# A change to a kernel

A Trainium2 kernel in Tile for eight cores. Each change is traced through the code before it is run; then its result is given, and at the end why.

## The reference

~~~python
import numpy as np
import jax
import jax.numpy as jnp
def _softmax(x, axis=-1):
    return jax.nn.softmax(x, axis=axis)
def _gelu(x):
    return jax.nn.gelu(x, approximate=True)
def _silu(x):
    return jax.nn.silu(x)
def _sigmoid(x):
    return jax.nn.sigmoid(x)
def _layernorm(x, axis=-1, eps=1e-05):
    m = jnp.mean(x, axis=axis, keepdims=True)
    v = jnp.var(x, axis=axis, keepdims=True)
    return (x - m) / jnp.sqrt(v + eps)
def _scatter_add(tgt, idx, src, axis=0):
    return tgt.at[idx].add(src)
def _segment_sum(src, seg, n):
    return jax.ops.segment_sum(src, seg, n)
kernel_name = 'mk_xattn_ffn_d1_seqx_r4_265f0b'
def setup_float32(seed: int=0):
    np.random.seed(seed)
    _w = jnp.asarray
    def _rec_inputs():
        import jax
        import jax.numpy as jnp
        _rk = jax.random.key(0)
        x = 7.22e-05 + 1 * jax.random.normal(jax.random.fold_in(_rk, 1), (8, 112, 512), jnp.float32)
        _lenS = 112 - jax.random.randint(jax.random.fold_in(_rk, 7), (8,), 0, max(1, 112 // 4) + 1, jnp.int32)
        _lenS2 = 375 - jax.random.randint(jax.random.fold_in(_rk, 8), (8,), 0, max(1, 375 // 4) + 1, jnp.int32)
        _ctx_512P = jax.random.normal(jax.random.fold_in(_rk, 11), (8, 16, 128), jnp.float32)
        _ctx_512c = jax.random.dirichlet(jax.random.fold_in(_rk, 511), 0.3 * jnp.ones((16,), jnp.float32), (8, 375))
        _ctx_512t = jnp.einsum('bsk,bkd->bsd', _ctx_512c, _ctx_512P)
        _ctx_512t = _ctx_512t * jax.lax.rsqrt(jnp.mean(jnp.square(_ctx_512t)) + 1e-12) * 0.953939
        ctx_512 = -0.000514642 + 1.00011 * (_ctx_512t + 0.3 * jax.random.normal(jax.random.fold_in(_rk, 611), (8, 375, 128), jnp.float32))
        return (x, ctx_512)
    x, ctx_512 = _rec_inputs()
    def _L0_xattn_setup():
        import jax, jax.numpy as jnp
        import numpy as np
        B, S, H, NH, L = (2, 512, 512, 16, 128)
        HD = H // NH
        key = jax.random.key(0)
        k1, k2, k3, k4, k5 = jax.random.split(key, 5)
        scale = 0.02
        return {'q': jax.random.normal(k1, (B, S, H), dtype=jnp.float32), 'latent_kv': jax.random.normal(k2, (B, S, L), dtype=jnp.float32), 'Wq': jax.random.normal(k3, (H, H), dtype=jnp.float32) * scale, 'Wkv_expand': jax.random.normal(k4, (2 * H, L), dtype=jnp.float32) * scale, 'Wout': jax.random.normal(k5, (H, H), dtype=jnp.float32) * scale}
    _L0_xattn_all = _L0_xattn_setup()
    _L0_xattn_in = {k: v for k, v in _L0_xattn_all.items() if k in ('Wq', 'Wkv_expand', 'Wout')}
    del _L0_xattn_all
    def _L0_ffn_setup():
        import jax, jax.numpy as jnp
        import numpy as np
        TOP_K = 2
        key = jax.random.key(0)
        ks = jax.random.split(key, 6)
        B, S, H, F, E = (1, 512, 512, 352, 8)
        Fs = 2 * F
        std = jnp.float32(0.02)
        return {'hidden_states': jax.random.normal(ks[0], (B, S, H), jnp.float32), 'gate_weight': jax.random.normal(ks[1], (E, H), jnp.float32) * std, 'gate_up_weights': jax.random.normal(ks[2], (E, 2 * F, H), jnp.float32) * std, 'down_weights': jax.random.normal(ks[3], (E, H, F), jnp.float32) * std, 'shared_gate_up': jax.random.normal(ks[4], (2 * Fs, H), jnp.float32) * std, 'shared_down': jax.random.normal(ks[5], (H, Fs), jnp.float32) * std}
    _L0_ffn_all = _L0_ffn_setup()
    _L0_ffn_in = {k: v for k, v in _L0_ffn_all.items() if k in ('gate_weight', 'gate_up_weights', 'down_weights', 'shared_gate_up', 'shared_down')}
    del _L0_ffn_all
    return {'x': x, 'ctx_512': ctx_512, 'L0_xattn_Wq': _L0_xattn_in['Wq'], 'L0_xattn_Wkv_expand': _L0_xattn_in['Wkv_expand'], 'L0_xattn_Wout': _L0_xattn_in['Wout'], 'L0_ffn_gate_weight': _L0_ffn_in['gate_weight'], 'L0_ffn_gate_up_weights': _L0_ffn_in['gate_up_weights'], 'L0_ffn_down_weights': _L0_ffn_in['down_weights'], 'L0_ffn_shared_gate_up': _L0_ffn_in['shared_gate_up'], 'L0_ffn_shared_down': _L0_ffn_in['shared_down']}
def reference_float32(x, ctx_512, L0_xattn_Wq, L0_xattn_Wkv_expand, L0_xattn_Wout, L0_ffn_gate_weight, L0_ffn_gate_up_weights, L0_ffn_down_weights, L0_ffn_shared_gate_up, L0_ffn_shared_down):
    import jax
    import jax.numpy as jnp
    def _L0_xattn_ref(q, latent_kv, Wq, Wkv_expand, Wout):
        import jax, jax.numpy as jnp
        import numpy as np
        B, S, H, NH, L = (2, 512, 512, 16, 128)
        HD = H // NH
        b, sq, _ = q.shape
        sk = latent_kv.shape[1]
        qp = q @ Wq.T
        kv = latent_kv @ Wkv_expand.T
        k, v = jnp.split(kv, 2, axis=-1)
        qh = qp.reshape(b, sq, NH, HD).transpose(0, 2, 1, 3)
        kh = k.reshape(b, sk, NH, HD).transpose(0, 2, 1, 3)
        vh = v.reshape(b, sk, NH, HD).transpose(0, 2, 1, 3)
        inv_sqrt_d = 1.0 / jnp.sqrt(jnp.float32(HD))
        scores = jnp.einsum('bhqd,bhkd->bhqk', qh, kh) * inv_sqrt_d
        causal = jnp.tril(jnp.ones((sq, sk), dtype=bool))
        scores = jnp.where(causal, scores, jnp.finfo(scores.dtype).min)
        attn = jax.nn.softmax(scores, axis=-1)
        out = jnp.einsum('bhqk,bhkd->bhqd', attn, vh)
        out = out.transpose(0, 2, 1, 3).reshape(b, sq, H)
        return out @ Wout.T
    def _L0_ffn_ref(hidden_states, gate_weight, gate_up_weights, down_weights, shared_gate_up, shared_down):
        import jax, jax.numpy as jnp
        import numpy as np
        TOP_K = 2
        B, S, H = hidden_states.shape
        E, twoF, _ = gate_up_weights.shape
        F = twoF // 2
        T = B * S
        x = hidden_states.reshape(T, H)
        logits = x @ gate_weight.T
        scores = jax.nn.softmax(logits, axis=-1)
        topk_w, topk_idx = jax.lax.top_k(scores, TOP_K)
        combine = jnp.zeros((T, E), x.dtype).at[jnp.arange(T)[:, None], topk_idx].add(topk_w)
        gu = jnp.einsum('th,efh->tef', x, gate_up_weights)
        act = jax.nn.silu(gu[..., :F]) * gu[..., F:]
        y = jnp.einsum('tef,te,ehf->th', act, combine, down_weights)
        Fs = shared_gate_up.shape[0] // 2
        sgu = x @ shared_gate_up.T
        sact = jax.nn.silu(sgu[:, :Fs]) * sgu[:, Fs:]
        y = y + sact @ shared_down.T
        return y.reshape(B, S, H)
    x = x + _L0_xattn_ref(_layernorm(x, axis=-1), ctx_512, L0_xattn_Wq, L0_xattn_Wkv_expand, L0_xattn_Wout)
    x = x + _L0_ffn_ref(_layernorm(x, axis=-1), L0_ffn_gate_weight, L0_ffn_gate_up_weights, L0_ffn_down_weights, L0_ffn_shared_gate_up, L0_ffn_shared_down)
    return x
_drawn_inputs = setup_float32
def setup_float32(seed=0):
    import zlib
    import numpy as np
    out = dict(_drawn_inputs(seed))
    spreads = {}
    factors = {'L0_xattn_Wq': 8.0,
     'L0_ffn_gate_weight': 5.505,
     'L0_ffn_gate_up_weights': 4.622,
     'L0_ffn_down_weights': 4.645,
     'L0_ffn_shared_gate_up': 3.661,
     'L0_ffn_shared_down': 3.662}
    for name, (base, spread) in spreads.items():
        noise = np.random.default_rng([zlib.crc32(name.encode()), seed]).standard_normal(out[name].shape)
        drawn = base * np.exp(spread * noise) if base else spread * noise
        out[name] = jnp.asarray(drawn.astype(out[name].dtype))
    for name, factor in factors.items():
        out[name] = (out[name] * factor).astype(out[name].dtype)
    return out
def setup_inputs():
    return {k: jnp.asarray(v).astype(jnp.bfloat16) for k, v in setup_float32(0).items()}
def reference(**inputs):
    out = reference_float32(**{k: v.astype(jnp.float32) for k, v in inputs.items()})
    return jax.tree.map(lambda v: v.astype(jnp.bfloat16), out)
~~~

## The kernel

This version passes the check below. Lines that stand in the diff are not repeated here, as marked.

~~~python
from concourse import mybir, bass
BF = mybir.dt.bfloat16
F32 = mybir.dt.float32
I32 = mybir.dt.int32
ACTF = mybir.ActivationFunctionType
ALU = mybir.AluOpType
AX = mybir.AxisListType
ET = mybir.EngineType
T = 112
H = 512
NH = 16
# ... lines 12 to 22 stand in the diff
NEG = -1e30
SCALE = 1.0 / (32.0 ** 0.5)
EPS = 1e-5
GROUPS = [list(range(8))]
ALL = ("core_a", "core_b", "hbm")
def input_shard_spec():
    return {
        "x": (ALL, None, None),
        "ctx_512": (ALL, None, None),
        "L0_ffn_gate_up_weights": (ALL, None, None),
        "L0_ffn_down_weights": (ALL, None, None),
        "L0_ffn_shared_gate_up": (ALL, None),
        "L0_ffn_shared_down": (None, ALL),
    }
def kernel(tc, ins, outs):
    nc = tc.nc
    out = outs[0]
    with tc.sbuf_pool(name="sb", bufs=1) as sb, tc.psum_pool(name="ps", bufs=1) as ps:
        _body(tc, nc, ins, out, sb, ps)
# ... lines 42 to 48 stand in the diff
        else:
            S.copy(o, i)
# ... lines 51 to 57 stand in the diff
    xn2 = sb.tile([T, H], BF, name="xn2")
# ... lines 59 to 70 stand in the diff
                        posm[:].unsqueeze(2).to_broadcast([T, E, CAP]), ALU.is_equal)
        return pm
    def fill(pm, snd):
        for k in range(4):
            d = bank(name="d")
            PE.matmul(d[:, 0:E * CAP], lhsT=xn2[:, k * 128:(k + 1) * 128], rhs=flat(pm[:]), start=True, stop=True)
            cast("sv"[k % 2], snd[:, :, k * CAP:(k + 1) * CAP],
                 d[:, 0:E * CAP].rearrange("p (a b) -> p a b", a=E))
    def pw_of(pm):
        pw = sb.tile([T, NT, E, SL], BF, name="pw", tag="pw", bufs=1)
        V.tensor_tensor(pw[:].rearrange("p t e a -> p e t a"), pm[:].rearrange("p e (t a) -> p e t a", t=NT),
                        comb[:].unsqueeze(2).unsqueeze(3).to_broadcast([T, E, NT, SL]), ALU.mult)
        return pw
# ... lines 84 to 124 stand in the diff
                                             repeat="R p f -> S p R f")
        cc.wait_inc(sem, inc, acquire=[gat[:, hf]])
    def store(hf):
        nc.sync.dma_start(out=out[:, :, hf * 256:(hf + 1) * 256].rearrange("b t h -> t b h"), in_=gat[:, hf])
    with tc.manual_schedule(engines={ET.PE, ET.Activation, ET.DVE, ET.SP}):
        x = sb.tile([T, H], BF, name="x")
        nc.sync.dma_start(out=x[:], in_=ins["x"][0])
        wq = sb.tile([128, 4, H], BF, name="wq")
        nc.sync.dma_start(out=wq[:], in_=ins["L0_xattn_Wq"].rearrange("(a p) l -> p a l", p=128))
        ctx = sb.tile([T, L], BF, name="ctx")
        nc.sync.dma_start(out=ctx[:], in_=ins["ctx_512"][0, 0:T, :])
        wkv = sb.tile([128, 4, 2, L], BF, name="wkv")
        nc.sync.dma_start(out=wkv[:], in_=ins["L0_xattn_Wkv_expand"].rearrange("(a p b) l -> p a b l", p=128, b=2))
        sgu = sb.tile([88, 2, H], BF, name="sgu")
        nc.sync.dma_start(out=sgu[:], in_=ins["L0_ffn_shared_gate_up"].rearrange("(a p) l -> p a l", p=88))
        sdn = sb.tile([128, 4, 88], BF, name="sdn")
        nc.sync.dma_start(out=sdn[:], in_=ins["L0_ffn_shared_down"].rearrange("(p a) l -> p a l", a=4))
        gw = sb.tile([E, H], BF, name="gw")
        nc.sync.dma_start(out=gw[:], in_=ins["L0_ffn_gate_weight"][:, :])
        wo = sb.tile([128, 4, H], BF, name="wo")
        nc.sync.dma_start(out=wo[:], in_=ins["L0_xattn_Wout"].rearrange("(a p) l -> p a l", p=128))
        wgu = sb.tile([128, 2, 3, H], BF, name="wgu")
        gu_in = ins["L0_ffn_gate_up_weights"][0].rearrange("(g f) h -> g f h", g=2)
        for g in range(2):
            nc.sync.dma_start(out=wgu[:, g, 0:2, :], in_=gu_in[g, 0:256, :].rearrange("(t p) h -> p t h", p=128))
        nc.sync.dma_start(out=wgu[0:96, :, 2, :], in_=gu_in[:, 256:352, :].rearrange("g p h -> p g h"))
        wdn = sb.tile([128, 4, F], BF, name="wdn")
        nc.sync.dma_start(out=wdn[:], in_=ins["L0_ffn_down_weights"][0].rearrange("(a p) l -> p a l", p=128))
        S.preload_act_table_set("natural_log_exp_and_others")
        G.memset(ident[:], 1.0)
        G.affine_select(out=ident[:], in_=ident[:], pattern=[[-1, 128]], compare_op=ALU.is_equal,
                        fill=0.0, base=0, channel_multiplier=1)
        epst = sb.tile([128, 1], F32, name="epst")
        G.memset(epst[:], EPS)
        mS = sb.tile([T, T], BF, name="mS")
        G.memset(mS[:], 0.0)
        G.affine_select(out=mS[:], in_=mS[:], pattern=[[-1, T]], compare_op=ALU.is_ge,
                        fill=NEG, base=0, channel_multiplier=1)
        vv = sb.tile([T, NH, 33], BF, name="vv")
        G.memset(vv[:, :, 32:33], 1.0)
        mT = sb.tile([T, T], BF, name="mT")
        G.memset(mT[:], 0.0)
        G.affine_select(out=mT[:], in_=mT[:], pattern=[[1, T]], compare_op=ALU.is_ge,
                        fill=NEG, base=0, channel_multiplier=-1)
        shw = sb.tile([128, 1216], BF, name="shw")
        G.memset(shw[:, 704:1216], 0.0)
        ones = sb.tile([T, 128], BF, name="ones")
        G.memset(ones[:], 1.0)
        up = sb.tile([T, T], BF, name="up")
# ... lines 174 to 189 stand in the diff
        mv1 = sb.tile([T, 2], F32, name="mv1")
        V.bn_aggr(mv1[:], st1[:])
        ln1 = sb.tile([T, 1], F32, name="ln1")
        S.activation(ln1[:], mv1[:, 1:2], ACTF.Ln, bias=epst[0:T, :])
        rs1 = sb.tile([T, 1], F32, name="rs1")
        S.activation(rs1[:], ln1[:], ACTF.Exp, scale=-0.5)
        xn = sb.tile([T, H], BF, name="xn")
        V.tensor_scalar(xn[:], x[:], mv1[:, 0:1], rs1[:], ALU.subtract, ALU.mult)
        tx = bank(BF, "tx")
        for k in range(4):
            PE.transpose(tx[:, k * T:(k + 1) * T], x[:, k * 128:(k + 1) * 128], ident[0:T, 0:T])
        xT = sb.tile([128, 4, T], BF, name="xT")
# ... lines 202 to 243 stand in the diff
                PE.matmul(qps[:, c * T:(c + 1) * T], lhsT=wqT[:, k, c].rearrange("p j d -> p (j d)"), rhs=xnT[:, k, :],
                          start=(k == 0 and c == 0), stop=(k == 3), skip_group_check=True)
        kps = bank(name="kps")
        for c in range(4):
            PE.matmul(kps[:, c * T:(c + 1) * T],
                      lhsT=wkT[:, c].rearrange("l j d b -> l (j d b)"),
                      rhs=ctxT[:], start=True, stop=True)
        qT = sb.tile([128, 4, T], BF, name="qT")
# ... lines 252 to 270 stand in the diff
        G.tensor_copy(ghl[:, 0, :], gcf[:])
        G.tensor_tensor(ghl[:, 1, :], gcf[:], ghl[:, 0, :], ALU.subtract)
        with tc.collective(replica_groups=GROUPS, shared_outs=[shT[:], rcv[:], yr[:], gat[:]], sems=6) as cc:
            inc = cc.remote_dma_broadcast_einops(shT[:], shw[:], remote_sem=cc.sems[0], repeat="R p f -> S p R f")
            cc.wait_inc(cc.sems[0], inc, acquire=[shT[:]])
            mSb = mS[:].unsqueeze(1).to_broadcast([T, 4, T])
            mTb = mT[:].unsqueeze(1).to_broadcast([T, 4, T])
            nm = sb.tile([T, 4, 4], BF, name="nm")
            sms, sts = {}, {}
            def smask(j, d, m, name):
                s = bank(name=name)
                d[j] = s[0:T, 0:4 * T].rearrange("p (a b) -> p a b", a=4)
                PE.matmul(d[j], lhsT=ident[0:T, 0:T], rhs=m, start=True, stop=False)
            def smax(j):
                for c in range(4):
                    PE.matmul(sms[j][:, c, :], lhsT=qT[32 * j:32 * j + 32, c, :], rhs=kT[32 * j:32 * j + 32, c, :],
                              start=False, stop=(c == 3))
                V.tensor_reduce(nm[:, j, :], sms[j], axis=AX.X, op=ALU.max, negate=True)
            def strans(j):
                for c in range(4):
                    PE.matmul(sts[j][:, c, :], lhsT=kT[32 * j:32 * j + 32, c, :], rhs=qT[32 * j:32 * j + 32, c, :],
                              start=False, stop=False)
            pT = sb.tile([T, 4, 4, T], BF, name="pT")
            def sexp(j):
                sv = sts[j]
                for c in range(4):
                    PE.matmul(sv[:, c, :], lhsT=nm[:, j, c:c + 1].to_broadcast([T, T]), rhs=ident[0:T, 0:T],
# ... lines 298 to 310 stand in the diff
            def ot(j, eng):
                tob = bank(BF, "tob")
                PE.transpose(tob[:, 0:T], on[:, j].rearrange("q c d -> q (c d)"), ident[0:T, 0:T])
                cast(eng, oT[:, j, :], tob[:, 0:T])
            def wotm(p):
                tw = bank(BF, "two")
                for jj in range(2):
                    for a in range(4):
                        j = 2 * p + jj
                        PE.transpose(tw[:, jj * 512 + a * 128: jj * 512 + (a + 1) * 128],
                                     wo[:, a, j * 128:(j + 1) * 128], ident[:])
                return tw
            def woe(eng, j, tw):
                cast(eng, woT[:, j, :], tw[:, (j % 2) * 512:(j % 2) * 512 + 512])
            ovs = {}
            def avm(j):
                ovs[j] = bank(name="ob")[0:T, 0:132].rearrange("q (c d) -> q c d", c=4)
                for c in range(4):
                    PE.matmul(ovs[j][:, c, :], lhsT=pT[:, j, c, :], rhs=vv[:, 4 * j + c, :], start=True, stop=True)
            def avn(j):
                ov = ovs[j]
                V.reciprocal(rd_[:, j, :], ov[:, :, 32])
                V.tensor_tensor(on[:, j], ov[:, :, 0:32], rd_[:, j, :].unsqueeze(2).to_broadcast([T, 4, 32]), ALU.mult)
            for j in range(3):
                smask(j, sms, mSb, "s")
            smax(0)
            smax(1)
# ... lines 338 to 363 stand in the diff
                    PE.transpose(tg[:, k * 16 + i * 8: k * 16 + i * 8 + 8], ghl[:, i, k * 128:(k + 1) * 128],
# ... lines 365 to 379 stand in the diff
                    PE.matmul(gwo_ps[:, m * 16:m * 16 + 16], lhsT=wo[:, a, m * 128:(m + 1) * 128],
                              rhs=gT[:, a].rearrange("p i e -> p (i e)"), start=(a == 0), stop=(a == 3))
# ... lines 382 to 416 stand in the diff
            S.activation(ln2[:], mv2[:, 1:2], ACTF.Ln, bias=epst[0:T, :])
            rs2 = sb.tile([T, 1], F32, name="rs2")
# ... lines 419 to 433 stand in the diff
            fill(pm, snd)
            inc = cc.remote_dma_broadcast_einops(rcv[:], snd[:], remote_sem=cc.sems[1], rearrange="R p S f -> S p R f")
            cc.wait_inc(cc.sems[1], inc, acquire=[rcv[:]])
            nb = sb.tile([T, 1], F32, name="nb")
            V.tensor_scalar(nb[:], m8[:, 0:1], rs2[:], -1.0, ALU.mult, ALU.mult)
            ex = sb.tile([T, E], F32, name="ex")
            sm = sb.tile([T, 1], F32, name="sm")
            S.activation(ex[:], lg[:], ACTF.Exp, bias=nb[:], scale=rs2[:], accum_out=sm[:])
            S.preload_act_table_set("silu_and_others")
            t2 = bank(BF, "t2")
            for k in range(4):
# ... lines 445 to 452 stand in the diff
            pw = pw_of(pm)
            tds = []
            for t in range(3):
                tw = bank(BF, "twd")
                for a in range(4):
                    PE.transpose(tw[0:FT[t], a * 128:(a + 1) * 128], wdn[:, a, FO[t]:FO[t] + FT[t]], ident[:])
                cast("vsv"[t], wdT[0:FT[t], t, :], tw[0:FT[t], 0:512])
            sact = sb.tile([88, 8, T], BF, name="sact")
            for i2 in range(2):
                gb = bank(name="sg")
                ub = bank(name="su")
                for i in range(4):
                    ii = 4 * i2 + i
                    for b, s0 in ((gb, 0), (ub, 4)):
                        for k in range(4):
                            o = k * 176 + 88 * (ii % 2)
                            PE.matmul(b[0:88, i * T:(i + 1) * T], lhsT=shT[:, s0 + ii // 2, o:o + 88], rhs=xn2T[:, k, :],
                                      start=(k == 0), stop=(k == 3))
                sg = sb.tile([88, 4 * T], F32, name="ssg", bufs=2)
                S.activation(sg[:], gb[0:88, 0:4 * T], ACTF.Silu)
# ... lines 473 to 528 stand in the diff
~~~

## The check

Each version is built for the chip and then run in the instruction-level simulator with its race detector on. The run must end, and the outputs must be finite and agree with the reference within bounds. A version can fail by a data race, a semaphore race, a deadlock, NaN or inf, wrong values, a read of memory that it has not written, or a refusal by the build. The simulator fills memory that was never written with NaN and refuses most reads of bytes that still belong to an earlier tile. Tile gives a tile its slot at its first write; tiles of one tag take their slots in the order in which the code first writes them, while other ready work may be reordered; a deadlock over slots is found when the kernel is built. The race detector takes semaphore waits and drains, with what follows from them, as order. Queue order serves between TensorE's matmuls and transposes, except in the row-tile case below; on another engine it does not order a compute instruction's write after an earlier compute instruction's read, whatever the distance. It also counts as data races, when nothing orders them, two engines on one PSUM bank and 32-partition quadrant, reads included; two matmuls from different row tiles of one tiling mode into one bank and quadrant; and two Pool instructions in which different Q7 cores both read or both write the same 16 partitions, the cores being counted from each operand's start partition. A wait on an engine's compute instruction covers its earlier compute instructions. Most reads of SBUF or PSUM bytes last written under another tensor's name are refused, padding included.

## Change 1, to the kernel above

~~~diff
--- before.py
+++ after.py
@@ -12,11 +12,12 @@
 L = 128
 F = 352
 E = 8
-SL = 14
-NT = 4
+SL = 16
+NT = 3
 CAP = SL * NT
-HS = CAP // 2
-NS = E * HS
+ROUNDS = 3
+OFF = 256.0
+PARTS = ((0, 2), (2, 3))
 PAY = 4 * CAP + 2
 FT = (128, 128, 96)
 FO = (0, 128, 256)
@@ -42,7 +43,7 @@
 def _body(tc, nc, ins, out, sb, ps):
     V, S, G, PE = nc.vector, nc.scalar, nc.gpsimd, nc.tensor
     def bank(dt=F32, name="bk"):
-        return ps.tile([128, 512 if dt == F32 else 1024], dt, name=name, tag="bank", bufs=7)
+        return ps.tile([128, 512 if dt == F32 else 1024], dt, name=name, tag="bank", bufs=8)
     def cast(eng, o, i):
         if eng == "v":
             V.tensor_copy(o, i)
@@ -51,7 +52,7 @@
     def flat(ap):
         return ap.rearrange("p a b -> p (a b)")
     rcv = sb.tile([128, E, PAY], BF, name="rcv")
-    yr = sb.tile([T, NT, H], BF, name="yr")
+    yr = sb.tile([128, NT, H], BF, name="yr")
     shT = sb.tile([128, 8, 1216], BF, name="shT")
     res = sb.tile([T, H], BF, name="res")
     gat = sb.tile([T, 2, 8, H // 2], BF, name="gat")
@@ -59,12 +60,11 @@
     mask = sb.tile([T, E], BF, name="mask")
     posm = sb.tile([T, E], BF, name="posm")
     comb = sb.tile([T, E], BF, name="comb")
-    x1 = ps.tile([128, 512], F32, name="x1")
     fli = sb.tile([1, 1], I32, name="fli")
     wguT = sb.tile([128, 4, 2, F], BF, name="wguT")
     wdT = sb.tile([128, 3, H], BF, name="wdT")
     ident = sb.tile([128, 128], BF, name="ident")
-    iot = sb.tile([T, 2, CAP], BF, name="iot")
+    iot = sb.tile([T, ROUNDS, CAP], BF, name="iot")
     def slots(rd):
         pm = sb.tile([T, E, CAP], BF, name="pm", tag="pm", bufs=1)
         V.tensor_tensor(pm[:], iot[:, rd, :].unsqueeze(1).to_broadcast([T, E, CAP]),
@@ -84,41 +84,40 @@
     def pw_transposed(pw):
         tp = bank(BF, "tp")
         for t in range(NT):
-            PE.transpose(tp[0:T, t * T:(t + 1) * T], pw[:, t, :, :].rearrange("p e a -> p (e a)"), ident[0:T, 0:T])
-        pwT = sb.tile([T, NT, T], BF, name="pwT", tag="pwT", bufs=1)
-        cast("s", flat(pwT[:]), tp[0:T, 0:NT * T])
+            PE.transpose(tp[:, t * T:(t + 1) * T], pw[:, t, :, :].rearrange("p e a -> p (e a)"), ident[0:T, 0:T])
+        pwT = sb.tile([128, NT, T], BF, name="pwT", tag="pwT", bufs=1)
+        cast("s", flat(pwT[:]), tp[:, 0:NT * T])
         return pwT
     def expert(hf, f):
+        lo, hi = PARTS[hf]
+        ns = E * (hi - lo) * SL
         rv = rcv[:, :, 0:4 * CAP].rearrange("p r (k s) -> p r k s", k=4)
         gu = bank(name="gu")
         for g in range(2):
             for k in range(4):
-                PE.matmul(gu[0:FT[f], g * NS:(g + 1) * NS].rearrange("p (a b) -> p a b", a=E),
+                PE.matmul(gu[0:FT[f], g * ns:(g + 1) * ns].rearrange("p (a b) -> p a b", a=E),
                           lhsT=wguT[:, k, g, FO[f]:FO[f] + FT[f]],
-                          rhs=rv[:, :, k, hf * HS:(hf + 1) * HS], start=(k == 0), stop=(k == 3))
-        sg = sb.tile([128, NS], F32, name="esg", tag="esg", bufs=3)
-        S.activation(sg[0:FT[f], :], gu[0:FT[f], 0:NS], ACTF.Silu)
+                          rhs=rv[:, :, k, lo * SL:hi * SL], start=(k == 0), stop=(k == 3))
+        sg = sb.tile([128, 2 * E * SL], F32, name="esg", tag="esg", bufs=3)
+        S.activation(sg[0:FT[f], 0:ns], gu[0:FT[f], 0:ns], ACTF.Silu)
         ac = sb.tile([128, 2, E, SL], BF, name="eac", tag="eac", bufs=6)
-        V.tensor_tensor(ac[0:FT[f]].rearrange("p t r a -> p r t a"),
-                        sg[0:FT[f], :].rearrange("p (r t a) -> p r t a", r=E, t=2),
-                        gu[0:FT[f], NS:2 * NS].rearrange("p (r t a) -> p r t a", r=E, t=2), ALU.mult)
+        V.tensor_tensor(ac[0:FT[f], 0:hi - lo].rearrange("p t r a -> p r t a"),
+                        sg[0:FT[f], 0:ns].rearrange("p (r t a) -> p r t a", r=E, a=SL),
+                        gu[0:FT[f], ns:2 * ns].rearrange("p (r t a) -> p r t a", r=E, a=SL), ALU.mult)
         return ac
     def down(t, acts, ysb):
         y = bank(name="y")
         for f in range(3):
-            PE.matmul(y[0:T, :], lhsT=acts[f][0:FT[f], t % 2, :, :].rearrange("p r a -> p (r a)"),
+            PE.matmul(y[:, :], lhsT=acts[f][0:FT[f], t % 2, :, :].rearrange("p r a -> p (r a)"),
                       rhs=wdT[0:FT[f], f, :], start=(f == 0), stop=(f == 2))
-        if t % 2 == 0:
-            cast("s", ysb[:, t, :], y[0:T, :])
-        else:
-            cast("v", ysb[:, t, 0:256], y[0:T, 0:256])
-            cast("s", ysb[:, t, 256:512], y[0:T, 256:512])
+        cast("svs"[t], ysb[:, t, :], y[:, :])
     def send_y(cc, sem, hf, ysb):
-        inc = cc.remote_dma_broadcast_einops(yr[:, 2 * hf:2 * hf + 2, :], ysb[:, 2 * hf:2 * hf + 2, :],
-                                             remote_sem=sem, rearrange="R (S a) t f -> S (R a) t f", sizes={"S": 8})
-        cc.wait_inc(sem, inc, acquire=[yr[:, 2 * hf:2 * hf + 2, :]])
-    def combine(pwT, t, lo, hi, last):
-        PE.matmul(x1[0:T, lo:hi], lhsT=pwT[:, t, :], rhs=yr[:, t, lo:hi], start=False, stop=last,
+        lo, hi = PARTS[hf]
+        inc = cc.remote_dma_broadcast_einops(yr[:, lo:hi, :], ysb[:, lo:hi, :], remote_sem=sem,
+                                             rearrange="R (S a) t f -> S (R a) t f", sizes={"S": 8})
+        cc.wait_inc(sem, inc, acquire=[yr[:, lo:hi, :]])
+    def combine(x1, pwT, t, hh, last):
+        PE.matmul(x1[hh], lhsT=pwT[:, t, :], rhs=yr[:, t, hh * 256:(hh + 1) * 256], start=False, stop=last,
                   skip_group_check=True)
     def gather(cc, sem, hf):
         inc = cc.remote_dma_broadcast_einops(gat[:, hf], res[:, hf * 256:(hf + 1) * 256], remote_sem=sem,
@@ -174,16 +173,17 @@
         G.memset(up[:], 1.0)
         G.affine_select(out=up[:], in_=up[:], pattern=[[1, T]], compare_op=ALU.is_gt,
                         fill=0.0, base=0, channel_multiplier=-1)
-        for rd in range(2):
-            G.iota(iot[:, rd, :], pattern=[[1, CAP]], base=-128 + rd * CAP, channel_multiplier=0,
+        for rd in range(ROUNDS):
+            G.iota(iot[:, rd, :], pattern=[[1, CAP]], base=-int(OFF) + rd * CAP, channel_multiplier=0,
                    allow_small_or_imprecise_dtypes=True)
         snd = sb.tile([128, E, PAY], BF, name="snd")
         G.memset(snd[:, :, 4 * CAP:PAY], 0.0)
         zz = sb.tile([128, 512], BF, name="zz")
         V.memset(zz[:], 0.0)
+        wm = bank(name="wm")
         def warm(n):
             for i in range(n):
-                PE.matmul(x1[:, :], lhsT=zz[:, 0:128], rhs=zz[:], start=True, stop=True)
+                PE.matmul(wm[:, :], lhsT=zz[:, 0:128], rhs=zz[:], start=True, stop=True)
         warm(4)
         st1 = sb.tile([T, 6], F32, name="st1")
         V.bn_stats(st1[:], x[:])
@@ -202,42 +202,44 @@
         cast("s", flat(xT[:]), tx[:, 0:4 * T])
         warm(2)
         wqT = sb.tile([128, 4, 4, 4, 32], BF, name="wqT")
-        def wqt(kk):
+        def wqt(k):
             tw = bank(BF, "tw")
-            for j in range(2):
-                for a in range(4):
-                    PE.transpose(tw[:, j * 512 + a * 128: j * 512 + (a + 1) * 128],
-                                 wq[:, a, (2 * kk + j) * 128:(2 * kk + j + 1) * 128], ident[:])
-            for j in range(2):
-                cast("vs"[j], wqT[:, 2 * kk + j].rearrange("p c j d -> p j c d"),
-                     tw[:, j * 512:(j + 1) * 512].rearrange("p (j c d) -> p j c d", j=4, c=4))
+            for a in range(4):
+                PE.transpose(tw[:, a * 128:(a + 1) * 128], wq[:, a, k * 128:(k + 1) * 128], ident[:])
+            cast("vs"[k % 2], wqT[:, k].rearrange("p c j d -> p j c d"),
+                 tw[:, 0:512].rearrange("p (j c d) -> p j c d", j=4, c=4))
         wqt(0)
+        wqt(1)
         txn = bank(BF, "txn")
         for k in range(4):
             PE.transpose(txn[:, k * T:(k + 1) * T], xn[:, k * 128:(k + 1) * 128], ident[0:T, 0:T])
+        xnT = sb.tile([128, 4, T], BF, name="xnT")
+        cast("v", flat(xnT[:]), txn[:, 0:4 * T])
+        wqt(2)
+        wqt(3)
         tb = bank(BF, "tb")
         PE.transpose(tb[:, 0:T], ctx[:], ident[0:T, 0:T])
-        wqt(1)
-        xnT = sb.tile([128, 4, T], BF, name="xnT")
-        cast("v", flat(xnT[:]), txn[:, 0:4 * T])
         ctxT = sb.tile([L, T], BF, name="ctxT")
         cast("s", ctxT[:], tb[:, 0:T])
-        gj = sb.tile([E, H], F32, name="gj")
-        gm = sb.tile([E, 1], F32, name="gm")
-        S.activation(gj[:], gw[:], ACTF.Identity, scale=1.0 / H, accum_out=gm[:])
-        tkv = bank(BF, "tkv")
+        tk = bank(BF, "tk")
         for a in range(2):
             for b in range(2):
-                PE.transpose(tkv[:, (2 * b + a) * 128:(2 * b + a + 1) * 128], wkv[:, a, b, :], ident[:])
-        for a in range(2, 4):
+                PE.transpose(tk[:, (2 * b + a) * 128:(2 * b + a + 1) * 128], wkv[:, a, b, :], ident[:])
+        tv = bank(BF, "tv")
+        for a in range(2):
             for b in range(2):
-                PE.transpose(tkv[:, (2 * a + b) * 128:(2 * a + b + 1) * 128], wkv[:, a, b, :], ident[:])
+                PE.transpose(tv[:, (2 * a + b) * 128:(2 * a + b + 1) * 128], wkv[:, 2 + a, b, :], ident[:])
         wkT = sb.tile([L, 4, 4, 16, 2], BF, name="wkT")
         for b in range(2):
             cast("v", wkT[:, :, :, :, b].rearrange("l c j d -> l j c d"),
-                 tkv[:, b * 256:(b + 1) * 256].rearrange("l (j c d) -> l j c d", j=4, c=4))
+                 tk[:, b * 256:(b + 1) * 256].rearrange("l (j c d) -> l j c d", j=4, c=4))
         wvT = sb.tile([L, 2, 2, 128], BF, name="wvT")
-        cast("s", wvT[:].rearrange("l a b p -> l (a b p)"), tkv[:, 512:1024])
+        cast("s", wvT[:].rearrange("l a b p -> l (a b p)"), tv[:, 0:512])
+        ts = bank(BF, "ts")
+        for k in range(4):
+            for r in range(2):
+                PE.transpose(ts[:, k * 176 + r * 88: k * 176 + r * 88 + 88], sgu[:, r, k * 128:(k + 1) * 128],
+                             ident[0:88, 0:88])
         qps = bank(name="qps")
         for k in range(4):
             for c in range(4):
@@ -252,19 +254,18 @@
         cast("v", flat(qT[:]), qps[:, 0:4 * T])
         kT = sb.tile([128, 4, T], BF, name="kT")
         cast("s", flat(kT[:]), kps[:, 0:4 * T])
-        ts = bank(BF, "ts")
-        for k in range(4):
-            for r in range(2):
-                PE.transpose(ts[:, k * 176 + r * 88: k * 176 + r * 88 + 88], sgu[:, r, k * 128:(k + 1) * 128],
-                             ident[0:88, 0:88])
+        vps = bank(name="vps")
+        PE.matmul(vps[0:T, :].rearrange("t (a p b) -> t a p b", a=2, p=128), lhsT=ctxT[:],
+                  rhs=wvT[:].rearrange("l a b p -> l a p b"), start=True, stop=True)
+        cast("s", vv[:, :, 0:32], vps[0:T, :].rearrange("t (h d) -> t h d", h=NH))
+        cast("s", shw[:, 0:704], ts[:, 0:704])
         ts2 = bank(BF, "ts2")
         for a in range(4):
             PE.transpose(ts2[0:88, a * 128:(a + 1) * 128], sdn[:, a, :], ident[:])
-        vps = bank(name="vps")
-        PE.matmul(vps[0:T, :].rearrange("t (a p b) -> t a p b", a=2, p=128), lhsT=ctxT[:],
-                  rhs=wvT[:].rearrange("l a b p -> l a p b"), start=True, stop=True)
-        cast("s", shw[:, 0:704], ts[:, 0:704])
         cast("s", shw[0:88, 704:1216], ts2[0:88, 0:512])
+        gj = sb.tile([E, H], F32, name="gj")
+        gm = sb.tile([E, 1], F32, name="gm")
+        S.activation(gj[:], gw[:], ACTF.Identity, scale=1.0 / H, accum_out=gm[:])
         gcf = sb.tile([E, H], F32, name="gcf")
         ghl = sb.tile([E, 2, H], BF, name="ghl")
         G.tensor_scalar(gcf[:], gw[:], gm[:], None, ALU.subtract)
@@ -298,13 +299,17 @@
                               start=False, stop=(c == 3))
                 S.activation(pT[:, j, :, :], sv, ACTF.Exp, scale=SCALE)
             woT = sb.tile([128, 4, H], BF, name="woT")
-            def wgut(k, eng):
+            def wgutm(k):
                 tw = bank(BF, "twg")
                 for g in range(2):
                     for t in range(3):
                         PE.transpose(tw[:, g * F + FO[t]: g * F + FO[t] + FT[t]],
                                      wgu[0:FT[t], g, t, k * 128:(k + 1) * 128], ident[0:FT[t], 0:FT[t]])
+                return tw
+            def wgute(eng, k, tw):
                 cast(eng, wguT[:, k, :, :].rearrange("p a b -> p (a b)"), tw[:, 0:2 * F])
+            def wgut(k, eng):
+                wgute(eng, k, wgutm(k))
             rd_ = sb.tile([T, 4, 4], F32, name="rd")
             on = sb.tile([T, 4, 4, 32], BF, name="on")
             oT = sb.tile([128, 4, T], BF, name="oT")
@@ -338,26 +343,27 @@
             smax(2)
             smask(3, sms, mSb, "s")
             smax(3)
-            cast("s", vv[:, :, 0:32], vps[0:T, :].rearrange("t (h d) -> t h d", h=NH))
             smask(0, sts, mTb, "st")
+            smask(1, sts, mTb, "st")
             strans(0)
+            strans(1)
             sexp(0)
-            smask(1, sts, mTb, "st")
-            strans(1)
             sexp(1)
             smask(2, sts, mTb, "st")
+            smask(3, sts, mTb, "st")
             strans(2)
+            strans(3)
             sexp(2)
-            smask(3, sts, mTb, "st")
-            strans(3)
             sexp(3)
-            two0 = wotm(0)
-            woe("v", 0, two0)
             avm(0)
             avn(0)
-            woe("v", 1, two0)
             avm(1)
             avn(1)
+            two0 = wotm(0)
+            avm(2)
+            avn(2)
+            woe("v", 0, two0)
+            ot(0, "v")
             tg = bank(BF, "tg")
             for k in range(4):
                 for i in range(2):
@@ -365,15 +371,15 @@
                                  ident[0:E, 0:E])
             gT = sb.tile([128, 4, 2, E], BF, name="gT")
             cast("s", gT[:].rearrange("p a b c -> p (a b c)"), tg[:, 0:64])
+            woe("s", 1, two0)
+            avm(3)
+            avn(3)
+            ot(1, "v")
             two1 = wotm(1)
             woe("s", 2, two1)
             woe("s", 3, two1)
-            avm(2)
-            ot(0, "v")
-            avn(2)
-            avm(3)
-            ot(1, "v")
-            avn(3)
+            ot(2, "v")
+            ot(3, "v")
             gwo_ps = bank(name="gwo_ps")
             for m in range(4):
                 for a in range(4):
@@ -382,35 +388,34 @@
             gwo = sb.tile([128, 4, E], BF, name="gwo")
             with nc.allow_low_precision(reason="one rounding of a sum of two"):
                 V.tensor_reduce(gwo[:], gwo_ps[:, 0:64].rearrange("p (m i e) -> p m e i", m=4, i=2), axis=AX.X, op=ALU.add)
-            PE.matmul(x1[0:T, :], lhsT=ident[0:T, 0:T], rhs=x[:], start=True, stop=False)
             lps = bank(name="lps")
             for k in range(4):
-                for i in range(2):
-                    PE.matmul(lps[0:T, 0:8], lhsT=xT[:, k, :], rhs=gT[:, k, i, :], start=(k == 0 and i == 0), stop=False)
-            ot(2, "v")
-            for j in range(2):
-                PE.matmul(lps[0:T, 0:8], lhsT=oT[:, j, :], rhs=gwo[:, j, :], start=False, stop=False)
-                PE.matmul(x1[0:T, :], lhsT=oT[:, j, :], rhs=woT[:, j, :], start=False, stop=False)
-            ot(3, "v")
-            PE.matmul(lps[0:T, 0:8], lhsT=oT[:, 2, :], rhs=gwo[:, 2, :], start=False, stop=False)
-            PE.matmul(x1[0:T, :], lhsT=oT[:, 2, :], rhs=woT[:, 2, :], start=False, stop=False)
-            wgut(0, "s")
-            PE.matmul(lps[0:T, 0:8], lhsT=oT[:, 3, :], rhs=gwo[:, 3, :], start=False, stop=True)
-            st2 = sb.tile([T, 2, 6], F32, name="st2")
+                PE.matmul(lps[0:T, 0:16], lhsT=xT[:, k, :], rhs=gT[:, k].rearrange("p i e -> p (i e)"),
+                          start=(k == 0), stop=False)
+            x1t = [bank(name="x1a"), bank(name="x1b")]
+            x1 = [t[0:T, 0:256] for t in x1t]
             for hh in range(2):
-                PE.matmul(x1[0:T, hh * 256:(hh + 1) * 256], lhsT=oT[:, 3, :], rhs=woT[:, 3, hh * 256:(hh + 1) * 256],
-                          start=False, stop=(hh == 1))
+                PE.matmul(x1[hh], lhsT=ident[0:T, 0:T], rhs=x[:, hh * 256:(hh + 1) * 256], start=True, stop=False)
+            for j in range(3):
+                for hh in range(2):
+                    PE.matmul(x1[hh], lhsT=oT[:, j, :], rhs=woT[:, j, hh * 256:(hh + 1) * 256], start=False, stop=False)
+            for j in range(4):
+                PE.matmul(lps[0:T, 0:8], lhsT=oT[:, j, :], rhs=gwo[:, j, :], start=False, stop=(j == 3))
+            for hh in range(2):
+                PE.matmul(x1[hh], lhsT=oT[:, 3, :], rhs=woT[:, 3, hh * 256:(hh + 1) * 256], start=False, stop=True)
             lg = sb.tile([T, E], F32, name="lg")
-            cast("s", lg[:], lps[0:T, 0:8])
-            wgut(1, "s")
-            V.bn_stats(st2[:, 0, :], x1[0:T, 0:256])
+            V.tensor_reduce(lg[:], lps[0:T, 0:16].rearrange("p (i e) -> p e i", i=2), axis=AX.X, op=ALU.add)
             m8 = sb.tile([T, E], F32, name="m8")
             V.max(m8[:], lg[:])
             V.tensor_scalar(mask[:], lg[:], m8[:, 1:2], None, ALU.is_ge)
+            wgut(0, "s")
             pps = bank(name="pps")
             PE.matmul(pps[0:T, 0:8], lhsT=up[:], rhs=mask[:], start=True, stop=True)
             PE.matmul(pps[:, 8:16], lhsT=ones[:], rhs=mask[:], start=True, stop=True)
-            V.bn_stats(st2[:, 1, :], x1[0:T, 256:512])
+            st2 = sb.tile([T, 2, 6], F32, name="st2")
+            V.bn_stats(st2[:, 0, :], x1[0])
+            V.bn_stats(st2[:, 1, :], x1[1])
+            wgut(1, "s")
             mv2 = sb.tile([T, 2], F32, name="mv2")
             V.bn_aggr(mv2[:], st2[:])
             ln2 = sb.tile([T, 1], F32, name="ln2")
@@ -419,15 +424,16 @@
             S.activation(rs2[:], ln2[:], ACTF.Exp, scale=-0.5)
             nmu = sb.tile([T, 1], F32, name="nmu")
             V.tensor_scalar(nmu[:], mv2[:, 0:1], -1.0, None, ALU.mult)
-            V.scalar_tensor_tensor(posm[:], mask[:], -128.0, pps[0:T, 0:8], ALU.mult, ALU.add)
+            V.scalar_tensor_tensor(posm[:], mask[:], -OFF, pps[0:T, 0:8], ALU.mult, ALU.add)
             pm = slots(0)
-            wm = bank(name="wm")
-            for i in range(6):
-                PE.matmul(wm[:, :], lhsT=zz[:, 0:128], rhs=zz[:], start=True, stop=True)
+            tw2 = wgutm(2)
+            tw3 = wgutm(3)
+            for i in range(2):
+                PE.matmul(lps[:, :], lhsT=zz[:, 0:128], rhs=zz[:], start=True, stop=True)
             nmr = sb.tile([T, 1], F32, name="nmr")
             S.activation(nmr[:], nmu[:], ACTF.Identity, scale=rs2[:])
-            V.tensor_scalar(xn2[:, 0:256], x1[0:T, 0:256], mv2[:, 0:1], rs2[:], ALU.subtract, ALU.mult)
-            S.activation(xn2[:, 256:512], x1[0:T, 256:512], ACTF.Identity, bias=nmr[:], scale=rs2[:])
+            V.tensor_scalar(xn2[:, 0:256], x1[0], mv2[:, 0:1], rs2[:], ALU.subtract, ALU.mult)
+            S.activation(xn2[:, 256:512], x1[1], ACTF.Identity, bias=nmr[:], scale=rs2[:])
             cnt = sb.tile([128, 1], F32, name="cnt")
             V.tensor_reduce(cnt[:], pps[:, 8:16], axis=AX.X, op=ALU.max)
             V.tensor_copy(snd[:, :, 4 * CAP:4 * CAP + 1], cnt[:].unsqueeze(1).to_broadcast([128, E, 1]))
@@ -445,8 +451,8 @@
                 PE.transpose(t2[:, k * T:(k + 1) * T], xn2[:, k * 128:(k + 1) * 128], ident[0:T, 0:T])
             xn2T = sb.tile([128, 4, T], BF, name="xn2T")
             cast("v", flat(xn2T[:]), t2[:, 0:4 * T])
-            wgut(2, "s")
-            wgut(3, "v")
+            wgute("s", 2, tw2)
+            wgute("v", 3, tw3)
             rsm = sb.tile([T, 1], F32, name="rsm")
             V.reciprocal(rsm[:], sm[:])
             V.scalar_tensor_tensor(comb[:], ex[:], rsm[:], mask[:], ALU.mult, ALU.mult)
@@ -473,56 +479,57 @@
                 V.tensor_tensor(flat(sact[:, 4 * i2:4 * i2 + 4, :]), sg[:], ub[0:88, 0:4 * T], ALU.mult)
                 if i2 == 0:
                     pwT = pw_transposed(pw)
-            ysb = sb.tile([T, NT, H], BF, name="ysb")
+            ysb = sb.tile([128, NT, H], BF, name="ysb")
             a0 = [expert(0, f) for f in range(3)]
             a1 = [expert(1, 0)]
             down(0, a0, ysb)
+            a1.append(expert(1, 1))
             down(1, a0, ysb)
             send_y(cc, cc.sems[2], 0, ysb)
-            a1 += [expert(1, 1), expert(1, 2)]
+            a1.append(expert(1, 2))
             def shdown(i):
-                PE.matmul(x1[0:T, :].rearrange("t (p a) -> t p a", a=4), lhsT=sact[:, i, :],
-                          rhs=shT[0:88, i, 704:1216].rearrange("f (a p) -> f p a", a=4), start=False, stop=False,
-                          skip_group_check=True)
+                for hh in range(2):
+                    PE.matmul(x1[hh].rearrange("t (p a) -> t p a", a=4), lhsT=sact[:, i, :],
+                              rhs=shT[0:88, i, 704:1216].rearrange("f (a p) -> f p a", a=4)[:, hh * 64:hh * 64 + 64],
+                              start=False, stop=False, skip_group_check=True)
             shdown(0)
             shdown(1)
             down(2, a1, ysb)
-            down(3, a1, ysb)
             send_y(cc, cc.sems[3], 1, ysb)
             V.tensor_reduce(fli[:], rcv[0:1, :, 4 * CAP:4 * CAP + 1], axis=AX.XY, op=ALU.max)
             for i in range(2, 8):
                 shdown(i)
-            for t in range(2):
-                combine(pwT, t, 0, H, False)
             for hh in range(2):
-                for t in range(2, NT):
-                    combine(pwT, t, hh * 256, hh * 256 + 256, t == NT - 1)
-                cast("sv"[hh], res[:, hh * 256:(hh + 1) * 256], x1[0:T, hh * 256:(hh + 1) * 256])
+                for t in range(NT):
+                    combine(x1, pwT, t, hh, t == NT - 1)
+                cast("sv"[hh], res[:, hh * 256:(hh + 1) * 256], x1[hh])
                 gather(cc, cc.sems[4 + hh], hh)
                 store(hh)
     flag = nc.values_load(fli[0:1, 0:1], min_val=0, max_val=T)
     with tc.If(flag > CAP):
-        pm2 = slots(1)
         snd2 = sb.tile([128, E, PAY], BF, name="snd2")
+        ysb2 = sb.tile([128, NT, H], BF, name="ysb2")
         G.memset(snd2[:, :, 4 * CAP:PAY], 0.0)
-        fill(pm2, snd2)
-        pwT2 = pw_transposed(pw_of(pm2))
-        ysb2 = sb.tile([T, NT, H], BF, name="ysb2")
-        with tc.collective(replica_groups=GROUPS, shared_outs=[rcv[:], yr[:], gat[:]], sems=4) as c2:
-            inc = c2.remote_dma_broadcast_einops(rcv[:], snd2[:], remote_sem=c2.sems[0], rearrange="R p S f -> S p R f")
-            c2.wait_inc(c2.sems[0], inc, acquire=[rcv[:]])
+        for rd in range(1, ROUNDS):
+            pm2 = slots(rd)
+            fill(pm2, snd2)
+            pwT2 = pw_transposed(pw_of(pm2))
+            with tc.collective(replica_groups=GROUPS, shared_outs=[rcv[:], yr[:]], sems=3) as c2:
+                inc = c2.remote_dma_broadcast_einops(rcv[:], snd2[:], remote_sem=c2.sems[0],
+                                                     rearrange="R p S f -> S p R f")
+                c2.wait_inc(c2.sems[0], inc, acquire=[rcv[:]])
+                for hf, (lo, hi) in enumerate(PARTS):
+                    acts = [expert(hf, f) for f in range(3)]
+                    for t in range(lo, hi):
+                        down(t, acts, ysb2)
+                    send_y(c2, c2.sems[1 + hf], hf, ysb2)
+                for hh in range(2):
+                    for t in range(NT):
+                        combine(x1, pwT2, t, hh, t == NT - 1)
+        for hh in range(2):
+            cast("s", res[:, hh * 256:(hh + 1) * 256], x1[hh])
+        with tc.collective(replica_groups=GROUPS, shared_outs=[gat[:]], sems=2) as c3:
             for hf in range(2):
-                acts = [expert(hf, f) for f in range(3)]
-                down(2 * hf, acts, ysb2)
-                down(2 * hf + 1, acts, ysb2)
-                send_y(c2, c2.sems[1 + hf], hf, ysb2)
-            for t in range(NT):
-                combine(pwT2, t, 0, H, t == NT - 1)
-            cast("s", res[:], x1[0:T, :])
-            inc = 0
-            for hf in range(2):
-                inc += c2.remote_dma_broadcast_einops(gat[:, hf], res[:, hf * 256:(hf + 1) * 256],
-                                                      remote_sem=c2.sems[3], repeat="R p f -> S p R f")
-            c2.wait_inc(c2.sems[3], inc, acquire=[gat[:]])
+                gather(c3, c3.sems[hf], hf)
         for hf in range(2):
             store(hf)
~~~

### Trace

1. Hunks in order.
- Constants: SL 16, NT 3, so CAP 48, PAY 194; ROUNDS 3, OFF 256, PARTS.
- `bank` goes from 7 to 8 slots and the separate `x1` PSUM tile goes.
- `yr` gets 128 partitions; `iot` gets 3 rounds.
- `pw_transposed`, `expert`, `down`, `send_y`, `combine`: widths, PARTS, x1 as two APs.
- `wm` is a `bank` tile, now written by `warm`.
- `wqt` per k; `tkv` split into `tk`/`tv`; `ts`, `vps`, `gj` move.
- `wgut` is split into `wgutm`/`wgute`; the attention tail is reordered.
- `lps` becomes 16 columns; `x1a`/`x1b` appear; `lg` becomes a reduce.
- posm uses OFF; `tw2`/`tw3` are held early; dummy matmuls go to `lps`.
- Expert tail in three parts; the overflow branch loops over two rounds, with a separate collective for `gat`.

2. Slot numbers. `posm = mask*-256 + pps`; the exclusive prefix is 0..111, so a selected token lies in -256..-145 and an unselected one in 0..111. `iot` covers -256..-209, -208..-161 and -160..-113. Can an unselected token match? The largest iota is -113, so no. bf16 holds integers exactly to magnitude 256. Three rounds give 144 slots, covering 112.

3. Payload. `fill` writes `d[:, 0:384]`, inside 512. The count goes to column 192 of 194, after `G.memset(snd[:, :, 4 * CAP:PAY], 0.0)`. The flag is read from column 192 under `rcv`. Counts up to 112 are exact, and each core maximises over the same eight counts, so all cores take the same branch.

4. `expert`. For hf 0, lo..hi is 0..2, ns=256, gate in columns 0..255 and up in 256..511: exactly one bank. The rhs columns are 0:32 per sender, 8*32=256. For hf 1, ns=128 and the rhs is 32:48. `sg[..., 0:ns]` is written before it is read. `ac[..., 0:1]` is written for hf 1; `down(2, ...)` reads index 2%2=0, the written one. `down(1, a0)` reads index 1 of hf 0, written.

5. `down`, `send_y` and `combine`. lhsT has 8*16=128 columns, so `y[:, :]` is fully written. Row r*16+a of `ysb` goes to core S=r and lands at R*16+a. `pw` columns are e*16+a and the transpose puts them on 128 partitions, 3*112=336 columns. `combine` contracts all 128 partitions of both. Are any rows unwritten? `yr[:, lo:hi]` is covered by eight senders of 16 rows each and acquired before the matmul.

6. x1 in two banks. `start=True` on the identity matmul per hh clears only its own bank; later matmuls use `start=False`. Bits on columns 0:256 stay set, since the Trainium skill's PSUM page says VectorE and ScalarE accesses do not change them; accumulation in `shdown`, `combine` and the overflow rounds therefore adds. `shdown` splits p as hh*64..+64 with column h=p*4+a, matching `"(p a) l -> p a l"`. ScalarE reading `x1[1]` for xn2 while VectorE reads `x1[0]` touches two banks; `x1[1]`'s earlier bn_stats comes before through mv2 and rs2. The cast of `res` for hh 0 beside PE writes to hh 1 is also on separate banks.

7. `lps`. The k loop writes columns 0:16; oT matmuls add to 0:8. The reduce `"p (i e) -> p e i"` gives column e plus column 8+e, so hi+lo plus the attention part. Columns 8:16 carry no final stop: could that be refused? `sms` has the same shape, stop only at c==3, and its columns c=0..2 are read in the passing version. The dummy matmuls overwrite `lps` after the VectorE read of `lg`, an order Tile's tracked WAR provides; nothing reads `lps` later.

8. Bank slots, early. `wm` ends with the printed `warm(2)`. Then `tx`, `tw` tiles, `txn`, `tb`, `tk`, `tv`, `ts`, `qps`, `kps`, `vps`, `ts2` each have a cast on V or S; `ts` stays longest. Does any cast stand behind PE work that needs its slot? `ts` is cast before `ts2` is cast and its cast needs only earlier PE work; `vps` is cast before it on S and is complete by then. No cycle.

9. Bank slots, late. Before tw2: lps, x1a, x1b, pps and the wgut(1) tile, with wgut(0) and wgut(1) casts already issued on S. tw2 and tw3 make at most eight even with both casts pending. Then `d`: held are x1a, x1b, pps, tw2, tw3 (lps freed after the dummies), leaving three. The cast of each `d` needs xn2 and earlier PE work only. `t2` comes before `wgute`, with at least three slots beside the held ones. Are x1a, x1b held to the end a block for experts? Six remain; gu and y are freed by S and V reads issued earlier than the need.

10. Attention reorder. `strans(0)` and `strans(1)` now adjoin and come from row tiles 0 and 32; do they share a bank? Destinations are `sts[0]` and `sts[1]`, two live tiles, so two banks. `ot(0)` follows `avn(0)`, and `ot(3)` follows `avn(3)`. `vv[:, :, 0:32]` is cast from `vps` before the avm matmuls, and column 32 comes from G.

11. Weights. `tk` holds (2b+a) for a 0..1 and the cast takes b*256, as before. `tv` column (2a+b)*128 equals the old upper half less 512. `wqt` writes each k once. `gj` and `gm` precede `gcf`.

12. Overflow branch. Round 1 then 2: `pm`, `pw` and `pwT` have one buffer; each one's last reader (fill, pw_of, transpose, combine) precedes the next write in code. `snd2` count columns are zeroed once and not rewritten. Could a fast core's round 2 overwrite `rcv` or `yr` still being read? Both are `shared_outs` of each round's collective, and the branch's first collective already reuses main-phase `rcv` this way with ready signals. `gat` is listed in `c3`, whose two gathers have their own semaphores; `store` follows. x1 finishes before `res` is cast. Semaphores: 6+3+3+2=14.

13. Forecast. No fault stands. The riskiest new access is x1a/x1b living in the rotating `bank` tag beside lps, pps, tw2 and tw3, closed by eight slots and by releases whose casts depend only on earlier work. Next is reuse of `rcv` per round, closed by `shared_outs=[rcv[:], yr[:]]`. A pass is expected.

Verdict before the run: it passes the check (chance of passing: 81 in 100).

### Result

The version passed the check.

## Why change 1 passed

A near version gave wrong values:

~~~text
AssertionError: relative error 9.516823e-01 > 2e-2
assert 0.9516822844361096 < 0.02
~~~

From that version to this one:

~~~diff
--- before.py
+++ after.py
@@ -490,6 +490,6 @@
             def shdown(i):
                 for hh in range(2):
-                    PE.matmul(x1[hh].rearrange("t (a p) -> t a p", a=4), lhsT=sact[:, i, :],
-                              rhs=shT[0:88, i, 704:1216].rearrange("f (a h p) -> f h a p", a=4, h=2)[:, hh],
+                    PE.matmul(x1[hh].rearrange("t (p a) -> t p a", a=4), lhsT=sact[:, i, :],
+                              rhs=shT[0:88, i, 704:1216].rearrange("f (a p) -> f p a", a=4)[:, hh * 64:hh * 64 + 64],
                               start=False, stop=False, skip_group_check=True)
             shdown(0)
~~~

The place where the change could most easily have broken is the column order of the shared down projection once `x1` became two 256-column halves.

The load `"(p a) l -> p a l", a=4` puts output row p*4+a in partition p, slot a. After the transposes, `shw` column 704 + a*128 + p therefore stands for output column h = p*4 + a. Half hh covers h from hh*256 to hh*256+255, which is p from hh*64 to hh*64+63 with all four a. The line `rearrange("f (a p) -> f p a", a=4)[:, hh * 64:hh * 64 + 64]` selects exactly that, and `x1[hh].rearrange("t (p a) -> t p a", a=4)` writes it at (p - hh*64)*4 + a.

The near version paired `"t (a p) -> t a p"` with `"f (a h p) -> f h a p"`. Its source for half hh held the right 256 values, since h there splits p into 64s, but the output was walked a-major, so the value for h = p*4+a landed at a*64 + (p - hh*64). Shapes match and every access is ordered, so only the comparison notices: finite values, relative error 9.516823e-01 against 2e-2. The rule comes from the code: source and destination must pair each value with the output column fixed by the `sdn` load.

On a chip. No chip run of this version is shown, and a pass in the simulator leaves that open.

The trace in hindsight. The forecast was right. Step 6 decided it, with "hh*64..+64 with column h=p*4+a, matching" the load. The sum in step 12, "Semaphores: 6+3+3+2=14", holds: with ROUNDS = 3 the printed sems are 6, two rounds of 3, and 2. Its words "the branch's first collective already reuses main-phase `rcv` this way" hold too, since the old `c2` listed `rcv[:]` in `shared_outs`; that ready signals guard this reuse is not visible in the kernel's lines. Step 7 compares with `sms` rather than testing the group check. The pass settles the doubts on `lps` columns 8:16 and the bank slots. Whether this input enters the overflow branch is not printed, so its two rounds stay open.

To carry over. When an accumulator is split into column halves, recompute for each half which source columns feed which output columns, from the load's interleave, on both operands of every matmul into it.
